# Graph edge aggregation, node MLP with residual, then slice attention

A Trainium2 kernel in raw Bass, and a series of changes to it. Each change is traced through the code, then its result is given.

Edge rows stream through a four-slot ring, and the tensor engine multiplies them with one-hot destination matrices to form sums over windows of 32 nodes; the vector engine adds each turned window into `agg` at a base loaded into a register. In the first 14 trips the node rows are normalised and sent through the node half of the first layer into `h1x`; in the last 11 trips `first_layer_edges` and `add_h1e` add the edge half of chunks 0 to 10, chunk by chunk, through PSUM banks 6 and 7. A conditional branch adds the edges that were left out when an edge lies outside its window. After the batches come two further MLP layers over 13 chunks, a second normalisation, and attention over softmax slice weights. Each engine runs its own instruction stream, and counting semaphores such as `win_psum`, `groups_added`, `h1e_psum` and `h1e_added` order all shared buffers and PSUM banks.

## The inputs

The reference program's inputs, by name, type and shape:

~~~text
x: float32 [6250, 256]
src: int32 [100000]
dst: int32 [100000]
edge_attr_256: float32 [100000, 256]
L0_gnn_W1: float32 [512, 256]
L0_gnn_b1: float32 [256]
L0_gnn_W2: float32 [256, 256]
L0_gnn_b2: float32 [256]
L0_gnn_W3: float32 [256, 256]
L0_gnn_b3: float32 [256]
L0_ffn_W_fx: float32 [256, 512]
L0_ffn_b_fx: float32 [512]
L0_ffn_W_x: float32 [256, 512]
L0_ffn_b_x: float32 [512]
L0_ffn_W_slice: float32 [64, 64]
L0_ffn_b_slice: float32 [64]
L0_ffn_W_q: float32 [64, 64]
L0_ffn_W_k: float32 [64, 64]
L0_ffn_W_v: float32 [64, 64]
L0_ffn_W_out: float32 [512, 256]
L0_ffn_b_out: float32 [256]
L0_ffn_temperature: float32 [1, 8, 1, 1]
~~~

## The kernel

This version passes the check below. Parts that the changes do not touch are left out, as marked.

~~~python
from contextlib import ExitStack
import concourse.bass as bass
from concourse import mybir
F32 = mybir.dt.float32
BF16 = mybir.dt.bfloat16
I32 = mybir.dt.int32
U16 = mybir.dt.uint16
ALU = mybir.AluOpType
ACT = mybir.ActivationFunctionType
AX = mybir.AxisListType
P = 128
UNROLL = 4
WINDOW = 32
CHUNK_GROUPS = 4
ROWS_PER_PART = 2
SUBTILES = CHUNK_GROUPS * ROWS_PER_PART
SUM_BANKS = (0, 1)
TURN_BANKS = (2, 3)
H1E_BANKS = (6, 7)
M_BANKS = (4, 6, 5, 7)
EPS_LN = 1e-5
EPS_NORM = 1e-5
CREDIT = 16
TWOS = 40
FOURS = 84
LAST_P = 112
X_TRIPS = 13
H1E_TRIP = 14
H1E_TILES = 11
def past(t, n):
    return not isinstance(t, int) or t >= n
def before(t, n):
    return not isinstance(t, int) or t < n
def sums_ahead(c, groups):
    if isinstance(c, int):
        return 2 * min(c, TWOS) + CHUNK_GROUPS * max(0, c - TWOS)
    return c * 2 if groups == 2 else c * CHUNK_GROUPS - 2 * TWOS
def run_batches(eng, step):
    def trip(i, groups, parts, what):
        for h in range(2):
            step(i * 2 + h, h, i, groups, parts, what)
    trip(0, 2, P, "x")
    trip(1, 2, P, "x")
    with eng.Fori(2, TWOS // UNROLL) as i:
        trip(i, 2, P, "x")
    with eng.Fori(TWOS // UNROLL, X_TRIPS - 1) as i:
        trip(i, 4, P, "x")
    trip(X_TRIPS - 1, 4, P, "x")
    trip(X_TRIPS, 4, P, "x")
    with eng.Fori(H1E_TRIP, FOURS // UNROLL) as i:
        trip(i, 4, P, "h1")
    with eng.Fori(FOURS // UNROLL, H1E_TRIP + H1E_TILES - 1) as i:
        trip(i, 4, LAST_P, "h1")
    trip(H1E_TRIP + H1E_TILES - 1, 4, LAST_P, "h1")
def run_steps(eng, step, total, peel_front, loop_trips):
    first = peel_front * UNROLL
    for t in range(first):
        step(t, t % UNROLL, t // UNROLL)
    with eng.Fori(peel_front, peel_front + loop_trips) as i:
        for s in range(UNROLL):
            step(i * UNROLL + s, s, i)
    for t in range((peel_front + loop_trips) * UNROLL, total):
        step(t, t % UNROLL, t // UNROLL)
def build(nc, x, dst, edges, w1, b1, w2, b2, w3, b3, w_fx, b_fx, w_x, b_x, w_slice, b_slice,
          w_q, w_k, w_v, w_out, b_out, temperature, out):
    N, F = x.shape
    E = edges.shape[0]
    KF = F // P
    H = temperature.shape[1]
    D, G = w_slice.shape
    S = H * G
    PAIRS = S // P
    TILES = -(-N // P)
    NPAD = TILES * P
    LAST_ROWS = N - (TILES - 1) * P
    CHUNK_EDGES = P * SUBTILES
    LAST_EDGES = LAST_P * SUBTILES
    LAST_GROUP = LAST_P * ROWS_PER_PART
    E_LAST = FOURS * CHUNK_EDGES
    CHUNKS = FOURS + -(-(E - E_LAST) // LAST_EDGES)
    FULL_CHUNKS = CHUNKS - 1
    E_TAIL = E_LAST + (FULL_CHUNKS - FOURS) * LAST_EDGES
    TAIL_WHOLE = (E - E_TAIL) // LAST_GROUP
    TAIL_GROUPS = TAIL_WHOLE + 1
    TAIL_PARTS = (E - E_TAIL - TAIL_WHOLE * LAST_GROUP) // ROWS_PER_PART
    FEW = CHUNKS - FOURS
    BATCHES = CHUNKS // 2
    X_PAIRS = (-(-N // P) - 1) // 2
    ALL_SUMS = 2 * TWOS + CHUNK_GROUPS * (FULL_CHUNKS - TWOS) + TAIL_GROUPS
    WIDE = 488
    WIDES = -(-(N + WINDOW) // WIDE)
    AGG = WIDE * WIDES
    CLEAR_A = KF * AGG * 5 // 8
    SCALE = float(D) ** -0.5
    assert F == KF * P and P == 2 * G and D == G and S == 512 and AGG >= N + WINDOW
    MLP_CHUNKS = (TILES - 1) // 4
# ... lines 97 to 99 left out
    with ExitStack() as ctx:
        def sb(name, shape, dt=F32):
            return ctx.enter_context(nc.sbuf_tensor(name, shape, dt))
        def sem(name):
            return ctx.enter_context(nc.semaphore(name))
# ... lines 105 to 117 left out
        def part(start, size):
            return ring_mem[:, start:start + size]
# ... lines 120 to 206 left out
        ps = ctx.enter_context(nc.psum_tensor("ps", [P, 8, 512], F32))
# ... lines 208 to 297 left out
        def words(v):
            return v.bitcast(U16).rearrange("p (n h) -> p h n", h=2)
        def tiles_of(t0, n):
            return x_sb[:, bass.ds(t0, n), :]
        @block.sync
        def _(sp):
            def chunk_rows(c, groups, parts):
                if parts == P:
                    rows = edges[bass.ds(c * CHUNK_EDGES, CHUNK_EDGES), :]
                else:
                    rows = edges[bass.ds(c * LAST_EDGES + (E_LAST - FOURS * LAST_EDGES), LAST_EDGES), :]
                return rows.rearrange("(g p k) f -> p g (k f)", g=groups, p=parts)
            def slot(s, groups, parts):
                return ring8[0:parts, s].rearrange("p (g k) f -> p g (k f)", g=groups)
            sp.dma_start(dst_one[0:TWOS, :], dst[0:TWOS * CHUNK_EDGES].rearrange("(c e) -> c e", e=CHUNK_EDGES)
                         ).then_inc(dst0_in, 16)
            def rest_of_dst():
                sp.dma_start(dst_two[0:FOURS - TWOS, :], dst[TWOS * CHUNK_EDGES:E_LAST].rearrange(
                    "(c e) -> c e", e=CHUNK_EDGES)).then_inc(dst_in, 16)
                sp.dma_start(dst_few[0:FEW - 1, 0:LAST_EDGES], dst[E_LAST:E_TAIL].rearrange(
                    "(c e) -> c e", e=LAST_EDGES)).then_inc(dst_in, 16)
                row = dst.rearrange("(a e) -> a e", a=1)
                tail = E - E_TAIL
                ends = TAIL_GROUPS * LAST_GROUP
                sp.dma_start(dst_few[FEW - 1:FEW, 0:tail], row[:, E_TAIL:E]).then_inc(dst_in, 16)
                sp.dma_start(dst_few[FEW - 1:FEW, tail:ends], row[:, E - (ends - tail):E]).then_inc(dst_in, 16)
                sp.dma_start(dst_few[FEW - 1:FEW, ends:LAST_EDGES], row[:, E - (LAST_EDGES - ends):E]).then_inc(dst_in, 16)
            def tail_chunk(s, done):
                whole = E_TAIL + TAIL_WHOLE * LAST_GROUP
                sp.dma_start(ring[0:LAST_P, s, 0:TAIL_WHOLE].rearrange("p g k f -> p g (k f)"),
                             edges[E_TAIL:whole, :].rearrange("(g p k) f -> p g (k f)", p=LAST_P,
                                                              k=ROWS_PER_PART)).then_inc(done, 16)
                sp.dma_start(ring[0:TAIL_PARTS, s, TAIL_WHOLE].rearrange("p k f -> p (k f)"),
                             edges[whole:E, :].rearrange("(p k) f -> p (k f)", k=ROWS_PER_PART)).then_inc(done, 16)
            def batch(b, h, i, groups, parts, what):
                for j in range(2):
                    c, s = b * 2 + j, h * 2 + j
                    if past(c, UNROLL):
                        sp.wait_ge(win_psum, c - (UNROLL - 1))
                    if before(c, FULL_CHUNKS):
                        sp.dma_start(slot(s, groups, parts), chunk_rows(c, groups, parts)).then_inc(edge_in[s], 16)
                    else:
                        tail_chunk(s, edge_in[s])
                    if isinstance(c, int) and c == 0:
                        rest_of_dst()
                if isinstance(b, int) and b == 1:
                    sp.wait_ge(x_clear, 1)
                    sp.dma_start(x_sb[0:LAST_ROWS, TILES - 1, :], x[(TILES - 1) * P:N, :]).then_inc(x_tail_in, 16)
                if what == "x" and before(b, X_PAIRS):
                    if past(b, 1):
                        sp.wait_ge(x_in, b * 16)
                    sp.dma_start(tiles_of(b * 2, 2),
                                 x[bass.ds(b * (2 * P), 2 * P), :].rearrange("(t p) f -> p t f", p=P)
                                 ).then_inc(x_in, 16)
                if isinstance(b, int) and b == X_PAIRS + 2:
                    sp.dma_start(w1b_sb, w1[F:2 * F, :].rearrange("(k p) n -> p k n", p=P)).then_inc(w1b_in, 16)
                    sp.dma_start(w2_sb, w2.rearrange("(k p) n -> p k n", p=P)).then_inc(w2_in, 16)
# ... lines 355 to 366 left out
            for hh in range(2):
                sp.dma_start(blk_s[hh * D:(hh + 1) * D, hh * G:(hh + 1) * G], w_slice).then_inc(fold_in, 16)
            sp.wait_ge(prep_v, 27)
            far = sp.value_load(far_i[0:1, 0:1], min_val=0, max_val=1)
            def reload(c, groups, parts):
                sp.wait_ge(gen_group, c + 1)
                sp.dma_start(slot(0, groups, parts), chunk_rows(c, groups, parts)).then_inc(gen_e_in, 16)
                if parts == P:
                    ids = dst[bass.ds(c * CHUNK_EDGES, CHUNK_EDGES)]
                else:
                    ids = dst[bass.ds(c * LAST_EDGES + (E_LAST - FOURS * LAST_EDGES), LAST_EDGES)]
                sp.dma_start(g_dst[0:parts, :].rearrange("p (g k) -> p g k", g=groups),
                             ids.rearrange("(g p k) -> p g k", g=groups, p=parts)).then_inc(gen_d_in, 16)
            def reload_last():
                whole = E_TAIL + TAIL_WHOLE * LAST_GROUP
                n = TAIL_WHOLE * ROWS_PER_PART
                sp.wait_ge(gen_group, FULL_CHUNKS + 1)
                tail_chunk(0, gen_e_in)
                sp.dma_start(g_dst[0:LAST_P, 0:n].rearrange("p (g k) -> p g k", k=ROWS_PER_PART),
                             dst[E_TAIL:whole].rearrange("(g p k) -> p g k", p=LAST_P, k=ROWS_PER_PART)
                             ).then_inc(gen_d_in, 16)
                sp.dma_start(g_dst[0:TAIL_PARTS, n:n + ROWS_PER_PART],
                             dst[whole:E].rearrange("(p k) -> p k", k=ROWS_PER_PART)).then_inc(gen_d_in, 16)
            with sp.If(far > 0):
                with sp.Fori(0, TWOS) as c:
# ... lines 392 to 408 left out
            def turn_tile(t, s, i):
                sp.wait_ge(split_ready, t + 1)
                sp.dma_start_transpose(sw_t[:, bass.ds(t, 1), :, :].rearrange("p t h (j n) -> p (t h j) n", n=P),
                                       halves[:, s % 2].rearrange("p h n -> p (h n)")).then_inc(turned[s % 2], 16)
# ... lines 413 to 425 left out
        def _(pool):
# ... lines 427 to 439 left out
            pool.wait_ge(x_clear, 1)
            pool.memset(rel[96:P, FOURS:CHUNKS, :], 0.0).then_inc(rel_clear, 1)
            pool.wait_ge(rel_clear, 1)
            for a, first in enumerate((TWOS, FOURS)):
                pool.iota(steps_of[:, a, :], [[UNROLL, H1E_TILES]], base=UNROLL * H1E_TRIP - first, channel_multiplier=-1,
                          allow_small_or_imprecise_dtypes=True).then_inc(lowest_ready, 1)
            pool.wait_ge(hot_ready, 1)
            pool.memset(big[:, CLEAR_A:KF * AGG], 0.0).then_inc(agg_clear, 1)
            pool.wait_ge(consts, 6)
            def rstd(mv, dest, n, ready, tiles_ready, step_sem, done, count):
                pool.wait_ge(ready, tiles_ready)
                pool.tensor_tensor(var_e[:, 0:n], mv, eps[:, 0:n], ALU.add).then_inc(step_sem, 1)
                pool.wait_ge(step_sem, count)
                pool.tensor_tensor(dest, var_e[:, 0:n], half[:, 0:n], ALU.pow).then_inc(done, 1)
            def ln_pair(i, n):
                pool.wait_ge(mv1_ready, i * 2 + n)
# ... lines 456 to 471 left out
            def add_b3(i, n):
                pool.tensor_tensor(tiles_of(i * 4, n), tiles_of(i * 4, n),
                                   b3_bc.unsqueeze(1).broadcast_to([P, n, F]), ALU.add).then_inc(xb3_ready, 1)
            def rstd_chunk(i, n):
                rstd(mv4[:, 0:n, 1], rstd2[:, bass.ds(i * 4, n)], n, mv2_ready, i * 4 + n, var2_ready,
                     rstd2_ready, i + 1)
# ... lines 478 to 497 left out
            def soft_step(t, s, i):
# ... lines 499 to 506 left out
                if past(t, 1) and before(t, TILES + 1):
                    pool.wait_ge(sw_ready, t)
                    pool.wait_ge(sw_summed, t)
                    pool.tensor_tensor(sw_sum, sw_sum, soft[:, (s - 1) % UNROLL, :], ALU.add).then_inc(sw_summed, 1)
            run_steps(pool, soft_step, TILES + 1, 1, (TILES - 1) // UNROLL - 1)
            pool.wait_ge(xn_used, TILES)
# ... lines 513 to 518 left out
            def residual(t, s, i):
                if past(t, UNROLL):
                    pool.wait_ge(y_ready, t - UNROLL + 1)
                pool.tensor_tensor(xo[:, s, :], x_sb[:, bass.ds(t, 1), :].rearrange("p a f -> p (a f)"),
                                   bout_bc, ALU.add).then_inc(xo_ready, 1)
            run_steps(pool, residual, TILES, 1, MLP_CHUNKS - 1)
        @block.scalar
        def _(act):
# ... lines 527 to 532 left out
            def norm_rows(i, n):
                act.wait_ge(rstd1_ready, i + 1)
                for a in range(n):
                    act.activation(xn[:, a, :], x_sb[:, bass.ds(i * 2 + a, 1), :].rearrange("p a f -> p (a f)"),
                                   ACT.Identity, bias=shift1[:, a:a + 1], scale=rstd1[:, a:a + 1]).then_inc(xn1_ready, 1)
            def copy_ln_t(i, n):
                act.wait_ge(ln_tp, i + 1)
                act.activation(ln_t[:, :, 0:n * P], ps[:, 4, :].rearrange("p (k c) -> p k c", k=KF)[:, :, 0:n * P],
                               ACT.Copy).then_inc(ln_t_ready, 1)
            def copy_h1x(i, n):
                for m in range(KF):
                    act.wait_ge(h1x_psum, i * 2 + (m + 1))
                    act.activation(h1x[:, m, bass.ds(i * 2 * P, n * P)], ps[:, 5 + m, 0:n * P],
                                   ACT.Identity, bias=b1_sb[:, m:m + 1]).then_inc(h1x_ready, 1)
            far_reg = []
            def evacuate(b, h, i, groups, parts, what):
# ... lines 549 to 551 left out
                if what == "x":
                    if past(b, 3):
                        copy_h1x(b - 3, 1 if isinstance(b, int) and b == X_PAIRS + 3 else 2)
                    if past(b, 2) and before(b, X_PAIRS + 3):
                        copy_ln_t(b - 2, 1 if isinstance(b, int) and b == X_PAIRS + 2 else 2)
                    if past(b, 1) and before(b, X_PAIRS + 1):
                        norm_rows(b - 1, 2)
                    if isinstance(b, int) and b == X_PAIRS + 1:
                        norm_rows(X_PAIRS, 1)
                if isinstance(b, int) and b == X_PAIRS + 3:
                    far_reg.append(act.value_load(far_i[0:1, 0:1], min_val=0, max_val=1))
            run_batches(act, evacuate)
            def relu_one(i, cols):
                act.wait_ge(h1e_added, i * 2 + 3)
                if past(i, 1):
                    act.wait_ge(l2_psum, i)
                act.activation(h1_t[:, :, 0:cols], h1x[:, :, bass.ds(i * 4 * P, cols)], ACT.Relu).then_inc(h1_ready, 1)
            def relu_two(i, cols, halves):
                act.wait_ge(l2_psum, i + 1)
                if past(i, 1):
                    act.wait_ge(l3_psum, i)
                for m in range(KF):
                    act.activation(h2_t[:, m, 0:cols], halves[m], ACT.Relu,
                                   bias=b2_sb[:, m:m + 1]).then_inc(h2_ready, 1)
            def l2_banks(parity):
                return [ps[:, 2 * parity + m, :] for m in range(KF)]
# ... lines 578 to 594 left out
            def copy_xn_t(t, b):
                act.wait_ge(tp_ready, t + 1)
                act.activation(xn_t[:, b], ps[:, 2 + b, 0:2 * P].rearrange("p (k n) -> p k n", k=KF),
                               ACT.Copy).then_inc(xn_t_ready, 1)
# ... lines 599 to 608 left out
                if before(t, TILES):
                    act.wait_ge(shifted, t + 1)
                    act.activation(soft[:, s, :], soft[:, s, :], ACT.Exp).then_inc(exp_ready, 1)
            relu_one(MLP_CHUNKS, P)
            relu_two(MLP_CHUNKS - 1, 4 * P, l2_banks((MLP_CHUNKS - 1) % 2))
            copy_xn_t(0, 0)
            relu_two(MLP_CHUNKS, P, [ps[:, 1, m * P:(m + 1) * P] for m in range(KF)])
            run_steps(act, soft_step, TILES + 2, 2, (TILES - 1) // UNROLL - 2)
            def merge_early(t):
                act.activation(words(early[:, t, :]), sw_t[:, t], ACT.Copy).then_inc(staged, 1)
            act.wait_ge(xn_used, TILES)
            act.activation(s_t[:, 1, :], ps[:, 5, :], ACT.Copy).then_inc(att_a, 1)
            act.wait_ge(biased, TILES)
# ... lines 622 to 658 left out
        def _(dve):
            done = [0]
            def then(ins):
                ins.then_inc(prep_v, 1)
                done[0] += 1
                return done[0]
            def one_hot(c, b):
                where = rel[:, bass.ds(c, 1), :].rearrange("p c t -> p (c t)")
                shape = [P, SUBTILES, WINDOW]
                dve.tensor_tensor(hot[:, b], iota_w[:, :].unsqueeze(1).broadcast_to(shape),
                                  where.unsqueeze(2).broadcast_to(shape), ALU.is_equal).then_inc(hot_ready, 1)
            def relative(rows, base, ids, to, low=None):
                n = base.shape[1]
                of = ids[0:rows, :].rearrange("c (g e) -> c g e", g=n)
                dve.wait_ge(prep_v, then(dve.tensor_reduce(base, of, AX.X, ALU.min)))
                low = 0.0 if low is None else lowest[0:rows, low:low + 1]
                dve.wait_ge(prep_v, then(dve.tensor_scalar(base, base, low, float(N), ALU.max, ALU.min)))
                for g in range(n):
                    made = then(dve.tensor_scalar(to[0:rows, 0:of.shape[1] * of.shape[2]].rearrange(
                        "c (g e) -> c g e", g=n)[:, g, :], of[:, g, :], base[:, g:g + 1], None, ALU.subtract))
                return made
            def into_table(c0, n, parts, bank):
                return then(dve.tensor_copy(rel[0:parts, c0:c0 + n, :],
                                            ps[0:parts, bank, 0:SUBTILES * n].rearrange("p (t c) -> p c t", c=n)))
            def into_bases(first, n, groups, bank, col):
                at = sums_ahead(first, groups)
                return then(dve.tensor_copy(
                    base_i[0:1, at:at + n * groups].rearrange("a (c g) -> a c g", g=groups),
                    ps[0:1, bank, col:col + n * groups].rearrange("a (g c) -> a c g", g=groups)))
# ... lines 688 to 693 left out
            dve.wait_ge(consts, 6)
            dve.tensor_scalar(row_ok[:, :], row_no[:, :], float(LAST_ROWS), None, ALU.is_lt).then_inc(groups_added, CREDIT)
            bases_one = into_bases(0, TWOS, 2, 7, 0)
            dve.wait_ge(lowest_ready, 2)
            dve.tensor_scalar(steps_of, steps_of, 0.0, float(UNROLL * P), ALU.is_le, ALU.mult).then_inc(lowest_ready, 1)
            dve.wait_ge(lowest_ready, 3)
            dve.tensor_reduce(lowest[:, :], steps_of, AX.X, ALU.add).then_inc(h1e_added, 1)
            dve.wait_ge(h1e_added, 1)
            dve.wait_ge(dst_in, 16 * 5)
            relative(FOURS - TWOS, base_two, dst_two, rel_two, 0)
            relative(FEW, base_few, dst_few[:, 0:LAST_EDGES], rel_few, 1)
            dve.wait_ge(agg_clear, 3)
            dve.wait_ge(prep_v, bases_one)
            def rest_of_table():
                dve.wait_ge(prep_t, 2)
                dve.wait_ge(rel_clear, 1)
                into_table(TWOS, FOURS - TWOS, P, 4)
                into_table(FOURS, FEW, LAST_P, 5)
                into_bases(TWOS, FOURS - TWOS, CHUNK_GROUPS, 5, 128)
                dve.wait_ge(prep_v, into_bases(FOURS, FEW, CHUNK_GROUPS, 5, 304))
                late = rel[:, TWOS:CHUNKS, :]
                dve.wait_ge(prep_v, then(dve.tensor_scalar(below, late, 0.0, 8192.0, ALU.is_lt, ALU.mult)))
                dve.wait_ge(prep_v, then(dve.tensor_tensor(late, late, below, ALU.add)))
                then(dve.tensor_reduce(far_one[:, :], rel[:, :, :].rearrange("p c t -> p (c t)"), AX.X, ALU.max))
            far_reg = []
            def far_flag():
                dve.wait_ge(prep_t, 3)
                dve.wait_ge(prep_v, then(dve.tensor_reduce(far_col[0:1, 0:1], ps[0:1, 7, 0:P], AX.X, ALU.max)))
                dve.wait_ge(prep_v, then(dve.tensor_scalar(far_i[0:1, 0:1], far_col[0:1, 0:1], float(WINDOW), None,
                                                           ALU.is_ge)))
                far_reg.append(dve.value_load(far_i[0:1, 0:1], min_val=0, max_val=1))
            base_regs = [dve.alloc_register(f"base{n}") for n in range(UNROLL * CHUNK_GROUPS)]
            base_of = [None] * len(base_regs)
            def norm_stats(i, a):
                dve.bn_stats(bn6[:, a, :], x_sb[:, bass.ds(i * 2 + a, 1), :].rearrange("p a f -> p (a f)")
                             ).then_inc(bn_done, 1)
            def norm_sums(i, n):
                dve.wait_ge(bn_done, i * 2 + n)
                dve.tensor_copy(carrier[:, :], bn6[:, 0, 0:1])
                for a in range(n):
                    dve.bn_aggr(mv1[:, a, :], bn6[:, a, :]).then_inc(mv1_ready, 1)
            def add_h1e(i, m, n=4, bank=None):
                at = ps[:, H1E_BANKS[m], 0:n * P] if bank is None else ps[:, bank + m, 0:n * P]
                cols = h1x[:, m, bass.ds(i * 4 * P, n * P)]
                dve.wait_ge(h1e_psum, i * 2 + (m + 1))
                dve.tensor_tensor(cols, cols, at, ALU.add).then_inc(h1e_added, 1)
            def batch(b, h, i, groups, parts, what):
                if isinstance(b, int) and b == 2:
                    rest_of_table()
                if before(b, BATCHES - 2):
                    dve.wait_ge(win_psum, b * 2 + 2)
                    for j in range(2):
                        one_hot(b * 2 + (UNROLL + j), h * 2 + j)
                if what == "h1":
                    if h == 0:
                        dve.wait_ge(h1x_ready, 2 * (X_PAIRS + 1))
                    add_h1e(i - H1E_TRIP, h)
                if h == 0:
                    n_regs = UNROLL * groups
                    dve.load(base_regs[0:n_regs], base_i[0:1, bass.ds(sums_ahead(b * 2, groups), n_regs)])
                    for n, r in enumerate(base_regs[0:n_regs]):
                        base_of[n] = dve.snap(r, min_val=0, max_val=N)
                dve.wait_ge(sums_ready, b + 1)
                turned_sums = ps[:, TURN_BANKS[h], :]
                for j in range(2):
                    c = b * 2 + j
                    for g in range(groups if before(c, FULL_CHUNKS) else TAIL_GROUPS):
                        dve.wait_ge(groups_added, sums_ahead(c, groups) + (CREDIT + g))
                        win = agg[:, :, bass.ds(base_of[(h * 2 + j) * groups + g], WINDOW)]
                        col, q = (0, j * 2 + g) if groups == 2 else (j * F, g)
                        found = turned_sums[:, col:col + F].rearrange("p (k n) -> p k n", k=KF)
                        dve.tensor_tensor(win, win, found[:, :, q * WINDOW:(q + 1) * WINDOW],
                                          ALU.add).then_inc(groups_added, 1)
                if isinstance(b, int) and b == 2:
                    far_flag()
                if what == "x" and before(b, X_PAIRS):
                    dve.wait_ge(x_in, b * 16 + 16)
                    for a in range(2):
                        norm_stats(b, a)
                    if past(b, 1):
                        dve.wait_ge(rstd1_ready, b)
                    norm_sums(b, 2)
                if isinstance(b, int) and b == X_PAIRS:
                    dve.wait_ge(x_tail_in, 16)
                    norm_stats(X_PAIRS, 0)
                    dve.wait_ge(rstd1_ready, X_PAIRS)
                    norm_sums(X_PAIRS, 1)
            run_batches(dve, batch)
            with dve.If(far_reg[0] > 0):
                dve.wait_ge(groups_added, CREDIT + ALL_SUMS)
                dve.memset(agg[:, :, 0:H1E_NODES], 0.0).then_inc(gen_h1, 1)
                for n in range(512 // WINDOW):
                    dve.tensor_scalar(g_iota[:, n * WINDOW:(n + 1) * WINDOW], iota_w[:, :], float(n * WINDOW), None,
                                      ALU.add).then_inc(gen_v, 1)
                dve.wait_ge(gen_h1, 1)
                dve.wait_ge(gen_v, 512 // WINDOW)
                dve.drain().then_inc(gen_group, 1)
                STEPS = 1 + WIDES
                PER_CHUNK = 3 + 2 * STEPS
                def far_chunk(c, steps):
                    ahead = c * PER_CHUNK + 512 // WINDOW
                    dve.wait_ge(gen_d_in, c * 16 + (16 if len(steps[1]) == UNROLL else 32))
                    dve.tensor_copy(g_abs, g_dst).then_inc(gen_v, 1)
                    dve.tensor_scalar(g_cov, rel[:, bass.ds(c, 1), :].rearrange("p c t -> p (c t)"),
                                      float(WINDOW), float(4 * AGG), ALU.is_lt, ALU.mult).then_inc(gen_v, 1)
                    dve.wait_ge(gen_v, ahead + 2)
                    dve.tensor_tensor(g_abs, g_abs, g_cov, ALU.add).then_inc(gen_v, 1)
                    for half_of, tiles in enumerate(steps):
                        made = half_of * WIDES
                        dve.wait_ge(gen_v, ahead + (3 + half_of * STEPS))
                        dve.tensor_scalar(g_win, g_abs, float(WIDE), None, ALU.add).then_inc(gen_v, 1)
                        with dve.Fori(0, WIDES) as w:
                            dve.wait_ge(gen_v, w + ahead + (4 + half_of * STEPS))
                            dve.tensor_scalar(g_win, g_win, float(WIDE), None, ALU.subtract).then_inc(gen_v, 1)
                            dve.wait_ge(gen_v, w + ahead + (5 + half_of * STEPS))
                            for t in tiles:
                                dve.tensor_scalar(g_hot[t % UNROLL], g_iota, g_win[:, t:t + 1], None,
                                                  ALU.is_equal).then_inc(gen_hot, 1)
                            dve.wait_ge(gen_sums, w + c * (2 * WIDES) + (made + 1))
                            view = agg[:, :, bass.ds(w * WIDE, WIDE)]
                            dve.tensor_tensor(view, view, ps[:, 0:2, 0:WIDE], ALU.add).then_inc(gen_added, 1)
                            dve.wait_ge(gen_added, w + c * (2 * WIDES) + (made + 1))
                    dve.memset(g_cov, 0.0).then_inc(gen_group, 1)
# ... lines 817 to 819 left out
                with dve.Fori(0, H1E_TILES) as i:
                    dve.wait_ge(gen_l1, i + 1)
                    cols = h1x[:, :, bass.ds(i * 4 * P, 4 * P)]
                    dve.tensor_tensor(cols, cols, ps[:, 6:8, :], ALU.add).then_inc(gen_h1, 1)
                dve.wait_ge(gen_h1, H1E_TILES + 1)
                dve.drain().then_inc(far_done, 1)
            def residual(i, n):
# ... lines 827 to 831 left out
                dve.tensor_tensor(rows, rows, ps[:, 4:6, :].rearrange("p b (t f) -> p (b t) f", f=F)[:, 0:n, :],
                                  ALU.add).then_inc(x2_ready, 1)
                dve.wait_ge(consts, 6)
                dve.wait_ge(x2_ready, i + 1)
# ... lines 836 to 842 left out
                dve.wait_ge(mv2_ready, i * 4 + n)
                dve.tensor_copy(mean2[:, bass.ds(i * 4, n)], mv4[:, 0:n, 0]).then_inc(mean2_ready, 1)
            def heads(v):
                return v.rearrange("p (h g) -> p h g", h=H)
            folded = [0]
            def fold_step(ins):
                ins.then_inc(fold_v, 1)
                folded[0] += 1
                return folded[0]
# ... lines 852 to 878 left out
            def soft_step(t, s, i):
# ... lines 880 to 885 left out
                if before(t, TILES):
                    dve.wait_ge(logits_ready, t + 1)
                    if past(t, UNROLL):
                        dve.wait_ge(split_ready, t - UNROLL + 1)
                        dve.wait_ge(xn_used, t - UNROLL + 1)
                        dve.wait_ge(sw_summed, t - UNROLL + 2)
                    dve.tensor_tensor(soft[:, s, :], ps[:, s % 2, :], c_bc, ALU.add).then_inc(biased, 1)
                    dve.wait_ge(biased, t + 1)
                    dve.tensor_reduce(mx[:, s, :], heads(soft[:, s, :]), AX.X, ALU.max).then_inc(max_ready, 1)
                if past(t, 1):
                    r = (s - 1) % UNROLL
                    dve.wait_ge(exp_ready, t)
                    dve.tensor_reduce(sm[:, r, :], heads(soft[:, r, :]), AX.X, ALU.add).then_inc(total_ready, 1)
                    dve.wait_ge(total_ready, t)
                    dve.reciprocal(rc[:, r, :], sm[:, r, :]).then_inc(recip_ready, 1)
# ... lines 901 to 914 left out
            def att_step(ins):
                ins.then_inc(att_v, 1)
                n_att[0] += 1
                return n_att[0]
            def by_pair(v):
                return v.rearrange("p (j g) -> p j g", j=PAIRS)
# ... lines 921 to 960 left out
            def finish(t, s, i):
                dve.wait_ge(y_psum, t + 1)
                dve.wait_ge(xo_ready, t + 1)
                if past(t, UNROLL):
                    dve.wait_ge(y_out[s // 2], i * 16)
                dve.tensor_tensor(o_sb[:, s, :], ps[:, s, 0:F], xo[:, s, :], ALU.add).then_inc(y_ready, 1)
            run_steps(dve, finish, TILES, 1, MLP_CHUNKS - 1)
        @block.tensor
        def _(pe):
            mm = nc.tensor.matmul
            tr = nc.tensor.transpose
            pe.wait_ge(consts, 6)
            def keep_busy(times, blocks, bank):
                for _ in range(times):
                    mm(ps[:, bank, 0:blocks * P].rearrange("p (a n) -> p a n", n=P), lhsT=ident[:, :],
                       rhs=ident[:, :].unsqueeze(1).broadcast_to([P, blocks, P]), start=True, stop=True)
            def into_columns(rows, groups, parts, of, bank):
                per = SUBTILES // groups
                by_tile = of[0:rows, 0:parts * SUBTILES].rearrange("c (g p k) -> c g k p", g=groups, p=parts)
# ... lines 980 to 982 left out
                return last
            def base_row(rows, base, bank, col):
                for g in range(base.shape[1]):
                    tr(ps[0:1, bank, col + g * rows:col + (g + 1) * rows], base[:, g:g + 1], ident[0:rows, 0:rows])
            def rest_of_table():
# ... lines 988 to 990 left out
                into_columns(FOURS - TWOS, CHUNK_GROUPS, P, rel_two, 4)
                into_columns(FEW, CHUNK_GROUPS, LAST_P, rel_few, 5).then_inc(prep_t, 1)
            def far_row():
                pe.wait_ge(prep_v, 25)
                tr(ps[0:1, 7, 0:P], far_one[:, 0:1], ident[:, :]).then_inc(prep_t, 1)
# ... lines 996 to 1000 left out
            def one_sum(b, h, j, g, t, q, col, parts, first, last):
                return mm(ps[q * WINDOW:(q + 1) * WINDOW, SUM_BANKS[h], col:col + F],
                          lhsT=hot[0:parts, h * 2 + j, t, :], rhs=ring8[0:parts, h * 2 + j, t, :], start=first, stop=last)
            def window_sums(b, h, i, groups, parts):
                per = SUBTILES // groups
                pe.wait_ge(hot_ready, b * 2 + 2)
                pe.wait_ge(edge_in[h * 2], i * 16 + 16)
                if groups == 2:
                    pe.wait_ge(edge_in[h * 2 + 1], i * 16 + 16)
                    for n in range(per):
                        for q in range(4):
                            last = one_sum(b, h, q // 2, q % 2, (q % 2) * per + n, q, 0, parts, n == 0, n == per - 1)
                    last.then_inc(win_psum, 2)
                    return
                for j in range(2):
                    tail = not before(b * 2 + j, FULL_CHUNKS)
                    if j == 1:
                        pe.wait_ge(edge_in[h * 2 + 1], i * 16 + (32 if tail else 16))
                    for n in range(per):
                        for g in range(TAIL_GROUPS if tail else groups):
                            rows = TAIL_PARTS if tail and g == TAIL_WHOLE else parts
                            last = one_sum(b, h, j, g, g * per + n, g, j * F, rows, n == 0, n == per - 1)
                    last.then_inc(win_psum, 1)
            def turn(b, h, groups):
                pe.wait_ge(win_ready, b + 1)
                if past(b, 2):
                    pe.wait_ge(groups_added, sums_ahead(b * 2 - 2, groups) + CREDIT)
                for n in range(groups // 2 * KF):
                    last = tr(ps[:, TURN_BANKS[h], n * P:(n + 1) * P], win_sb[:, h, n * P:(n + 1) * P], ident[:, :])
                last.then_inc(sums_ready, 1)
            def first_layer_edges(i, m, n=4, bank=None):
                to = ps[:, H1E_BANKS[m], 0:n * P] if bank is None else ps[:, bank + m, 0:n * P]
                for k in range(KF):
                    last = mm(to, lhsT=w1b_sb[:, k, m * P:(m + 1) * P], rhs=agg[:, k, bass.ds(i * 4 * P, n * P)],
                              start=(k == 0), stop=(k == KF - 1))
                return last
            def batch(b, h, i, groups, parts, what):
                window_sums(b, h, i, groups, parts)
                if isinstance(b, int) and b == 2:
                    pe.wait_ge(prep_v, 22)
                    pe.wait_ge(mlp_in, 16 * 3)
                if what == "x":
                    if past(b, 3):
                        first_layer_x(b - 3, 1 if isinstance(b, int) and b == X_PAIRS + 3 else 2)
                    if past(b, 2) and before(b, X_PAIRS + 3):
                        ln_transposes(b - 2, 1 if isinstance(b, int) and b == X_PAIRS + 2 else 2)
                else:
                    if h == 0:
                        pe.wait_ge(w1b_in, 16)
                        pe.wait_ge(h1x_ready, 2 * (X_PAIRS + 1))
                        pe.wait_ge(groups_added, sums_ahead(b * 2, groups) + CREDIT)
                    pe.wait_ge(h1e_added, (i - H1E_TRIP) * 2 + 1)
                    first_layer_edges(i - H1E_TRIP, h).then_inc(h1e_psum, 1)
                turn(b, h, groups)
                if isinstance(b, int) and b == 1:
                    rest_of_table()
                if isinstance(b, int) and b == 2:
                    far_row()
                if isinstance(b, int) and b == 3:
                    pe.wait_ge(prep_v, 27)
                    far_reg.append(pe.value_load(far_i[0:1, 0:1], min_val=0, max_val=1))
# ... lines 1062 to 1072 left out
                for m in range(KF):
                    for k in range(KF):
                        last = mm(ps[:, 5 + m, 0:n * P], lhsT=w1a_sb[:, k, m * P:(m + 1) * P],
                                  rhs=ln_t[:, k, 0:n * P], start=(k == 0), stop=(k == KF - 1))
                    last.then_inc(h1x_psum, 1)
            run_batches(pe, batch)
            def far_chunk(c, steps, parts):
                for half_of, tiles in enumerate(steps):
                    with pe.Fori(0, WIDES) as w:
                        pe.wait_ge(gen_e_in, c * 16 + (16 if len(steps[1]) == UNROLL else 32))
                        pe.wait_ge(gen_hot, w * len(tiles) + c * (2 * WIDES * UNROLL) + (
                            half_of * WIDES * UNROLL + len(tiles)))
                        for h in range(KF):
                            for t in tiles:
                                rows = parts[half_of]
                                last = mm(ps[:, h, 0:WIDE], lhsT=ring8[0:rows, 0, t, h * P:(h + 1) * P],
                                          rhs=g_hot[t % UNROLL][0:rows, 0:WIDE], start=(t == tiles[0]),
                                          stop=(t == tiles[-1]))
                        last.then_inc(gen_sums, 1)
            halves_of = [range(0, UNROLL), range(UNROLL, SUBTILES)]
            with pe.If(far_reg[0] > 0):
                with pe.Fori(0, FOURS) as c:
                    far_chunk(c, halves_of, (P, P))
                with pe.Fori(FOURS, FULL_CHUNKS) as c:
                    far_chunk(c, halves_of, (LAST_P, LAST_P))
                far_chunk(FULL_CHUNKS, [range(0, UNROLL), range(UNROLL, UNROLL + ROWS_PER_PART)], (LAST_P, TAIL_PARTS))
                pe.wait_ge(gen_group, CHUNKS + 1)
                with pe.Fori(0, H1E_TILES) as i:
                    pe.wait_ge(gen_h1, i + 1)
                    for m in range(KF):
                        last = first_layer_edges(i, m)
                    last.then_inc(gen_l1, 1)
            def layer2(i, cols, halves):
                pe.wait_ge(h1_ready, i + 1)
                if past(i, 2):
                    pe.wait_ge(h2_ready, i * 2 - 2)
                for m in range(KF):
                    for k in range(KF):
                        last = mm(halves[m], lhsT=w2_sb[:, k, m * P:(m + 1) * P],
                                  rhs=h1_t[:, k, 0:cols], start=(k == 0), stop=(k == KF - 1))
                last.then_inc(l2_psum, 1)
            def layer3(i, n):
                pe.wait_ge(h2_ready, i * 2 + 2)
                if past(i, 1):
                    pe.wait_ge(x2_ready, i)
                for a in range(n):
                    for k in range(KF):
                        last = mm(ps[:, 4 + a // 2, (a % 2) * F:(a % 2 + 1) * F],
                                  lhsT=h2_t[:, k, a * P:(a + 1) * P], rhs=w3_sb[:, k, :],
                                  start=(k == 0), stop=(k == KF - 1))
                last.then_inc(l3_psum, 1)
            def l2_banks(parity):
                return [ps[:, 2 * parity + m, :] for m in range(KF)]
            def fold_transposes():
                pe.wait_ge(wx_in, 16 * KF)
                pe.wait_ge(h1e_added, 2 * MLP_CHUNKS + 1)
                for k in range(KF):
                    for j in range(PAIRS):
                        last = tr(ps[:, 6 + k, j * P:(j + 1) * P], wx[k][:, j * P:(j + 1) * P], ident[:, :])
                last.then_inc(fold_t, 1)
            def fold_weights():
                pe.wait_ge(wx_ready, KF)
# ... lines 1135 to 1142 left out
                    last = mm(ps[:, 6, j * P:(j + 1) * P], lhsT=bx_rep[:, j, :], rhs=blk_s, start=True, stop=True)
                last.then_inc(fold_t, 1)
            pe.wait_ge(w2_in, 16)
            pe.wait_ge(groups_added, sums_ahead(CHUNKS - 2, CHUNK_GROUPS) + CREDIT)
            layer2(0, 4 * P, l2_banks(0))
            pe.wait_ge(groups_added, CREDIT + ALL_SUMS)
            pe.wait_ge(h1e_added, 2 * H1E_TILES + 1)
            for m in range(KF):
                first_layer_edges(MLP_CHUNKS - 1, m).then_inc(h1e_psum, 1)
            for m in range(KF):
                first_layer_edges(MLP_CHUNKS, m, n=1, bank=4).then_inc(h1e_psum, 1)
            layer2(1, 4 * P, l2_banks(1))
            pe.wait_ge(w3_in, 16)
            pe.wait_ge(h1e_added, 2 * (MLP_CHUNKS + 1) + 1)
            layer3(0, 4)
            fold_transposes()
            layer2(2, 4 * P, l2_banks(0))
            layer3(1, 4)
            fold_weights()
            layer2(3, 4 * P, l2_banks(1))
# ... lines 1163 to 1227 left out
            for n, bank in enumerate((0, 3, 7)):
                mm(ps[:, bank, 0:PAIRS * G], lhsT=wqkv[:, n, :], rhs=tok, start=True, stop=True).then_inc(att_p, 1)
            pe.wait_ge(att_a, 2)
            pe.wait_ge(att_v, 9)
# ... lines 1232 to 1264 left out
_INS = ['x', 'dst', 'edge_attr_256', 'L0_gnn_W1', 'L0_gnn_b1', 'L0_gnn_W2', 'L0_gnn_b2', 'L0_gnn_W3', 'L0_gnn_b3',
        'L0_ffn_W_fx', 'L0_ffn_b_fx', 'L0_ffn_W_x', 'L0_ffn_b_x', 'L0_ffn_W_slice', 'L0_ffn_b_slice',
        'L0_ffn_W_q', 'L0_ffn_W_k', 'L0_ffn_W_v', 'L0_ffn_W_out', 'L0_ffn_b_out', 'L0_ffn_temperature']
def kernel(**inputs):
# ... lines 1269 to 1273 left out
    args = [nc.dram_tensor(n, a.shape, mybir.dt.from_np(a.dtype), kind="ExternalInput").ap()
            for n, a in arrays.items()]
    out = nc.dram_tensor("result", inputs['x'].shape, F32, kind="ExternalOutput").ap()
# ... lines 1277 to 1279 left out
~~~

## The check

Each version is built for the chip and then run in the instruction-level simulator with its race detector on. The run must end, and the outputs must be finite and agree with the reference within bounds. A version can fail by a data race (a PSUM bank conflict among them), a semaphore race, a deadlock, NaN or inf, wrong values, a read of memory that it has not written, or a refusal by the build. The simulator fills memory that was never written with NaN and refuses most reads of bytes that still belong to an earlier tile.

## Change 1, to the kernel above

~~~diff
--- before.py
+++ after.py
@@ -562,7 +562,7 @@
                     far_reg.append(act.value_load(far_i[0:1, 0:1], min_val=0, max_val=1))
             run_batches(act, evacuate)
             def relu_one(i, cols):
-                act.wait_ge(h1e_added, i * 2 + 3)
+                act.wait_ge(h1e_added, i * 2 + 2)
                 if past(i, 1):
                     act.wait_ge(l2_psum, i)
                 act.activation(h1_t[:, :, 0:cols], h1x[:, :, bass.ds(i * 4 * P, cols)], ACT.Relu).then_inc(h1_ready, 1)
@@ -697,8 +697,8 @@
             dve.wait_ge(lowest_ready, 2)
             dve.tensor_scalar(steps_of, steps_of, 0.0, float(UNROLL * P), ALU.is_le, ALU.mult).then_inc(lowest_ready, 1)
             dve.wait_ge(lowest_ready, 3)
-            dve.tensor_reduce(lowest[:, :], steps_of, AX.X, ALU.add).then_inc(h1e_added, 1)
-            dve.wait_ge(h1e_added, 1)
+            dve.tensor_reduce(lowest[:, :], steps_of, AX.X, ALU.add).then_inc(lowest_ready, 1)
+            dve.wait_ge(lowest_ready, 4)
             dve.wait_ge(dst_in, 16 * 5)
             relative(FOURS - TWOS, base_two, dst_two, rel_two, 0)
             relative(FEW, base_few, dst_few[:, 0:LAST_EDGES], rel_few, 1)
@@ -1049,7 +1049,7 @@
                         pe.wait_ge(w1b_in, 16)
                         pe.wait_ge(h1x_ready, 2 * (X_PAIRS + 1))
                         pe.wait_ge(groups_added, sums_ahead(b * 2, groups) + CREDIT)
-                    pe.wait_ge(h1e_added, (i - H1E_TRIP) * 2 + 1)
+                    pe.wait_ge(h1e_added, (i - H1E_TRIP) * 2)
                     first_layer_edges(i - H1E_TRIP, h).then_inc(h1e_psum, 1)
                 turn(b, h, groups)
                 if isinstance(b, int) and b == 1:
@@ -1125,7 +1125,7 @@
                 return [ps[:, 2 * parity + m, :] for m in range(KF)]
             def fold_transposes():
                 pe.wait_ge(wx_in, 16 * KF)
-                pe.wait_ge(h1e_added, 2 * MLP_CHUNKS + 1)
+                pe.wait_ge(h1e_added, 2 * MLP_CHUNKS)
                 for k in range(KF):
                     for j in range(PAIRS):
                         last = tr(ps[:, 6 + k, j * P:(j + 1) * P], wx[k][:, j * P:(j + 1) * P], ident[:, :])
@@ -1146,14 +1146,14 @@
             pe.wait_ge(groups_added, sums_ahead(CHUNKS - 2, CHUNK_GROUPS) + CREDIT)
             layer2(0, 4 * P, l2_banks(0))
             pe.wait_ge(groups_added, CREDIT + ALL_SUMS)
-            pe.wait_ge(h1e_added, 2 * H1E_TILES + 1)
+            pe.wait_ge(h1e_added, 2 * H1E_TILES)
             for m in range(KF):
                 first_layer_edges(MLP_CHUNKS - 1, m).then_inc(h1e_psum, 1)
             for m in range(KF):
                 first_layer_edges(MLP_CHUNKS, m, n=1, bank=4).then_inc(h1e_psum, 1)
             layer2(1, 4 * P, l2_banks(1))
             pe.wait_ge(w3_in, 16)
-            pe.wait_ge(h1e_added, 2 * (MLP_CHUNKS + 1) + 1)
+            pe.wait_ge(h1e_added, 2 * (MLP_CHUNKS + 1))
             layer3(0, 4)
             fold_transposes()
             layer2(2, 4 * P, l2_banks(0))
~~~

The change makes the reduction into `lowest` increment `lowest_ready` instead of `h1e_added`, waits for `lowest_ready` at 4, and lowers the shown waits on `h1e_added` by one. Two things are to be checked: whether each lowered wait on `h1e_added` stands for the same finished `add_h1e` additions as before, and whether `lowest_ready` reaches 4 only once `lowest` is written.

In the kernel above the first increment of `h1e_added` is the reduction into `lowest`; each `add_h1e` stands behind `dve.wait_ge(h1e_added, 1)` on the same engine. A value k + 1 therefore meant k additions, ended in order, because VectorE's queue is strict FIFO (the Trainium skill, "PSUM — Partial Sum Buffer"). Without that increment k means the same k. Two additions per chunk give `i * 2 + 2` for chunks 0 to i, 22 for chunks 0 to 10, 24 for 0 to 11 and 26 for 0 to 12. In `batch`, `(i - H1E_TRIP) * 2` covers all earlier trips; at trip 14 it is 0, where the old 1 meant only the reduction, and `first_layer_edges` does not read `lowest`.

The two `pool.iota` calls raise `lowest_ready` to 2. The `tensor_scalar` waits for 2 and makes it 3; the reduction waits for 3 and makes it 4. Only the finished reduction can supply the fourth increment, so both `relative` calls that read `lowest` start after it is written.

Verdict: it passes the check.

Result: the version passed the check.

## Change 2, to the kernel above

~~~diff
--- before.py
+++ after.py
@@ -1049,7 +1049,7 @@
                         pe.wait_ge(w1b_in, 16)
                         pe.wait_ge(h1x_ready, 2 * (X_PAIRS + 1))
                         pe.wait_ge(groups_added, sums_ahead(b * 2, groups) + CREDIT)
-                    pe.wait_ge(h1e_added, (i - H1E_TRIP) * 2 + 1)
+                    pe.wait_ge(h1e_added, (i - H1E_TRIP) * 2)
                     first_layer_edges(i - H1E_TRIP, h).then_inc(h1e_psum, 1)
                 turn(b, h, groups)
                 if isinstance(b, int) and b == 1:
~~~

The change lowers by one the wait on `h1e_added` that precedes `first_layer_edges` in the tensor engine's `batch`, and leaves the increment from the `lowest` reduction in place. Two things are to be checked: whether the previous trip's `add_h1e` has read bank 6 before `m = 0` overwrites it, and whether the remaining waits, `groups_added` among them, order the same for bank 7 at `m = 1`.

The `lowest` reduction keeps its increment, so at trip i the value `(i - H1E_TRIP) * 2` stands for it and 2(i - 14) - 1 additions. The m = 0 addition of trip i - 1 has exactly that ordinal: at trip 15 the wait for 2 needs the reduction and `add_h1e(0, 0)`. Its read of bank 6 has ended when m = 0 overwrites the bank.

At m = 1 this count leaves out `add_h1e(i - 15, 1)`, the reader of bank 7. At `h == 0` of the same trip, however, the tensor engine has waited for `sums_ahead(b * 2, groups) + CREDIT`; with b = 30 that is 60 * 4 - 80 + 16 = 176, supplied by the last window addition of chunk 59. In batch 29 the vector engine runs `add_h1e(0, 1)` before the eight window additions of chunks 58 and 59, and its queue is strict FIFO (the Trainium skill, "PSUM — Partial Sum Buffer"). Bank 7 is free as well. At trip 14 no addition precedes, and `h1x_ready` at 50 covers the `copy_h1x` reads of bank 6.

Verdict: it passes the check.

Result: the version passed the check.

## Change 3, on top of change 1

~~~diff
--- before.py
+++ after.py
@@ -1153,7 +1153,7 @@
                 first_layer_edges(MLP_CHUNKS, m, n=1, bank=4).then_inc(h1e_psum, 1)
             layer2(1, 4 * P, l2_banks(1))
             pe.wait_ge(w3_in, 16)
-            pe.wait_ge(h1e_added, 2 * (MLP_CHUNKS + 1))
+            pe.wait_ge(h1e_added, 2 * (MLP_CHUNKS + 1) + 1)
             layer3(0, 4)
             fold_transposes()
             layer2(2, 4 * P, l2_banks(0))
~~~

The change raises by one the value of `h1e_added` that the tensor engine waits for before `layer3(0, 4)`. Two things are to be checked: whether the increments that the vector engine gives `h1e_added` over the whole kernel reach `2 * (MLP_CHUNKS + 1) + 1`, and whether all increments needed for that value can happen without tensor engine work placed after the wait.

In the version it starts from, the reduction into `lowest` increments `lowest_ready`, so `h1e_added` is raised by `add_h1e`, once per chunk and m. `MLP_CHUNKS` is 12; chunks 0 to 12 with two halves give 13 * 2 = 26. The new wait asks for 2 * 13 + 1 = 27.

Each addition waits for `h1e_psum` at `i * 2 + (m + 1)`. Above the wait the tensor engine has supplied 22 increments in the batches, two for `first_layer_edges(MLP_CHUNKS - 1, m)` and two for chunk 12: again 26. A 27th addition would need `h1e_psum` at 27, and the tensor engine can supply nothing more while it is held here.

The other engines stop behind it. The tensor engine waits for a count that the vector engine cannot give, so `layer3(0, 4)` never raises `l3_psum` from 0. On the scalar engine `relu_two` with i = 1 waits for `l3_psum` at 1 and parks. With `layer3` unissued, the second normalisation gets no rows either, and the kernel deadlocks.

Verdict: it deadlocks.

Result: the version deadlocked.

~~~text
DeadlockException: Deadlock detected!
simulate(): machine quiescent with 12 timeline(s) still parked — deadlock:
  The program has branches, so an instruction said to be still to come may never run.
  Core 0: PE is stuck at I-4991 (EventSemaphore, just before kernel.py:1120): h1e_added (Sem152) is 26 and must be >= 27. Everything found on this core that adds to it has run; DVE I-3486 (TensorTensor, kernel.py:739) is the last in program order.
  Core 0: PL is stuck at I-678 (TensorTensor, kernel.py:451): mv2_ready (Sem159) is 0 and must be >= 4. DVE I-3503 (BNStatsAggregate, kernel.py:842) would add 1, but comes 7 instructions after I-3494, where DVE is stuck; 20 more instructions would add to it.
[cut]
~~~

## Change 4, to the kernel above

~~~diff
--- before.py
+++ after.py
@@ -1125,7 +1125,7 @@
                 return [ps[:, 2 * parity + m, :] for m in range(KF)]
             def fold_transposes():
                 pe.wait_ge(wx_in, 16 * KF)
-                pe.wait_ge(h1e_added, 2 * MLP_CHUNKS + 1)
+                pe.wait_ge(h1e_added, 2 * MLP_CHUNKS)
                 for k in range(KF):
                     for j in range(PAIRS):
                         last = tr(ps[:, 6 + k, j * P:(j + 1) * P], wx[k][:, j * P:(j + 1) * P], ident[:, :])
@@ -1146,7 +1146,7 @@
             pe.wait_ge(groups_added, sums_ahead(CHUNKS - 2, CHUNK_GROUPS) + CREDIT)
             layer2(0, 4 * P, l2_banks(0))
             pe.wait_ge(groups_added, CREDIT + ALL_SUMS)
-            pe.wait_ge(h1e_added, 2 * H1E_TILES + 1)
+            pe.wait_ge(h1e_added, 2 * H1E_TILES)
             for m in range(KF):
                 first_layer_edges(MLP_CHUNKS - 1, m).then_inc(h1e_psum, 1)
             for m in range(KF):
~~~

The change lowers by one the waits on `h1e_added` in `fold_transposes` and before `first_layer_edges(MLP_CHUNKS - 1, m)`. Two things are to be checked: whether `add_h1e` for tile `H1E_TILES - 1` has read banks 6 and 7 before `first_layer_edges` overwrites them, and whether `add_h1e` for chunk `MLP_CHUNKS - 1` has read both banks before `fold_transposes` writes there.

Batch 49 is trip 24 with h = 1, and there the vector engine runs `add_h1e(i - H1E_TRIP, h)`, which is tile 10 with m = 1, before the window additions of chunks 98 and 99. The lowered value 22 counts the `lowest` reduction and 21 additions, so it ends with tile 10, m = 0, the reader of bank 6. The line just above it is `pe.wait_ge(groups_added, CREDIT + ALL_SUMS)`, a count that includes the last window addition of chunk 99. The vector queue is strict FIFO, so the m = 1 read of bank 7 has ended too when `first_layer_edges` writes both banks.

In `fold_transposes` the value 24 counts the reduction and 23 additions, which leaves out chunk 11 with m = 1. The call stands after `pe.wait_ge(h1e_added, 2 * (MLP_CHUNKS + 1) + 1)` on the same engine. That wait is for 27: the reduction and all 26 additions, among them numbers 23 and 24 for chunk 11. Both reads of banks 6 and 7 are over before the first transpose issues.

Verdict: it passes the check.

Result: the version passed the check.

## Change 5, to the kernel above

~~~diff
--- before.py
+++ after.py
@@ -1146,7 +1146,7 @@
             pe.wait_ge(groups_added, sums_ahead(CHUNKS - 2, CHUNK_GROUPS) + CREDIT)
             layer2(0, 4 * P, l2_banks(0))
             pe.wait_ge(groups_added, CREDIT + ALL_SUMS)
-            pe.wait_ge(h1e_added, 2 * H1E_TILES + 1)
+            pe.wait_ge(h1e_added, 2 * H1E_TILES)
             for m in range(KF):
                 first_layer_edges(MLP_CHUNKS - 1, m).then_inc(h1e_psum, 1)
             for m in range(KF):
~~~

The change lowers by one the wait on `h1e_added` that stands before `first_layer_edges(MLP_CHUNKS - 1, m)`. Two things are to be checked: whether the wait for `groups_added` at `CREDIT + ALL_SUMS` is met only after the `add_h1e` of tile `H1E_TILES - 1` with `m = 1`, and whether that addition has finished reading bank 7 before `first_layer_edges` writes it.

`ALL_SUMS` counts every window addition: `2 * TWOS` for the first chunks, `CHUNK_GROUPS` for each one up to chunk 98, and `TAIL_GROUPS` for chunk 99. `CREDIT` covers the 16 added with `row_ok`. The sum is reached only by the last window addition of chunk 99, in batch 49. That batch is trip 24 with h = 1, where the vector engine's `batch` calls `add_h1e(i - H1E_TRIP, h)`, tile 10 with m = 1, ahead of its loop over the windows of chunks 98 and 99. The `groups_added` wait therefore stands for more than this addition.

The addition into `h1x` reads bank 7 and is followed in a strict FIFO queue by those window additions, each of which waits for the increment of the one before it. Increments fire on completion, so the final count means that the bank 7 read is done. Bank 6 is covered twice: 22 is the `lowest` reduction and 21 additions, ending with tile 10, m = 0. `first_layer_edges(MLP_CHUNKS - 1, m)` then writes banks that no one reads.

Verdict: it passes the check.

Result: the version passed the check.

## Change 6, on top of change 1

~~~diff
--- before.py
+++ after.py
@@ -1029,7 +1029,7 @@
                     last = tr(ps[:, TURN_BANKS[h], n * P:(n + 1) * P], win_sb[:, h, n * P:(n + 1) * P], ident[:, :])
                 last.then_inc(sums_ready, 1)
             def first_layer_edges(i, m, n=4, bank=None):
-                to = ps[:, H1E_BANKS[m], 0:n * P] if bank is None else ps[:, bank + m, 0:n * P]
+                to = ps[:, H1E_BANKS[m], 0:n * P] if bank is None else ps[:, bank, m * P:m * P + n * P]
                 for k in range(KF):
                     last = mm(to, lhsT=w1b_sb[:, k, m * P:(m + 1) * P], rhs=agg[:, k, bass.ds(i * 4 * P, n * P)],
                               start=(k == 0), stop=(k == KF - 1))
~~~

The change makes `first_layer_edges`, when given a `bank`, write both values of `m` into that one bank at column `m * P` instead of into bank `bank + m`. Two things are to be checked: whether `add_h1e` reads the `m = 1` result where it is now written, and whether the `m = 1` matmuls and the `m = 0` read by `add_h1e` never access bank 4 at the same time.

For chunk 12 the tensor engine calls `first_layer_edges(MLP_CHUNKS, m, n=1, bank=4)`. Now m = 0 fills bank 4, columns 0 to 127, and m = 1 fills bank 4, columns 128 to 255. `add_h1e` still forms `ps[:, bank + m, 0:n * P]`, so its m = 1 operand is bank 5, which this chunk no longer writes. That is a fault in the values, but this read needs `h1e_psum` at 26.

The m = 0 addition is released earlier. It waits for `12 * 2 + 1`, or 25: 22 from the batches, two for chunk 11 and one for chunk 12 with m = 0. The loop over m has no wait inside, so the tensor engine goes on to the m = 1 matmuls in bank 4 while the vector engine reads columns 0 to 127 of that bank. Both use partitions 0 to 127.

Nothing orders the two. Disjoint columns do not help: the Trainium skill, "PSUM — Partial Sum Buffer", says that two engines on one bank and quadrant collide whatever bytes they touch. This is a data race.

Verdict: it fails with a data race.

Result: the version failed with a data race.

~~~text
PsumBankConflict: PSUM bank conflict (core 0): DVE READ(ps) and the earlier PE WRITE(ps) both use PSUM bank 4, partitions 0-31, and nothing orders them: the earlier instruction is PE instruction #1249 and engine DVE is only synchronized with PE instructions through #1247. Two engines may not access one 2048-byte PSUM bank within the same 32-partition quadrant at the same time, reads included and whether or not their bytes overlap (here partitions 0-127 on PE and 0-127 on DVE): the bank is one single-ported RAM per partition and the hardware does not arbitrate. On trn2 the NEFF runs to completion and NRT reports TRAINIUM_NC_ERROR_TYPE_PSUM_COLLISION (NRT_EXEC_COMPLETED_WITH_ERR, code 1004), a colliding read can return corrupted data and a colliding Activation or DVE write is mostly dropped; measured for every pairing of a PE write, an Activation read or write and a DVE read or write in one block, clean across quadrants and across banks. Order the two with a semaphore wait, or put them on different banks. (neuron-cc's scheduler fences such pairs, in a pass concourse does not run; Tile serializes the accesses to each PSUM bank.)
[cut]
~~~

## Change 7, on top of change 1

~~~diff
--- before.py
+++ after.py
@@ -1125,7 +1125,7 @@
                 return [ps[:, 2 * parity + m, :] for m in range(KF)]
             def fold_transposes():
                 pe.wait_ge(wx_in, 16 * KF)
-                pe.wait_ge(h1e_added, 2 * MLP_CHUNKS)
+                pe.wait_ge(h1e_added, 2 * MLP_CHUNKS + 1)
                 for k in range(KF):
                     for j in range(PAIRS):
                         last = tr(ps[:, 6 + k, j * P:(j + 1) * P], wx[k][:, j * P:(j + 1) * P], ident[:, :])
~~~

The change raises by one the value of `h1e_added` that `fold_transposes` waits for. Two things are to be checked: whether `h1e_added` reaches `2 * MLP_CHUNKS + 1` without tensor engine work that comes after this wait, and whether every `add_h1e` read of banks 6 and 7 has ended when the transposes of `wx` write those banks.

In the version it starts from, `h1e_added` counts only `add_h1e`, two per chunk, so `2 * MLP_CHUNKS + 1` is 25 and means the additions up to chunk 12 with m = 0. `fold_transposes()` is called right after `layer3(0, 4)`, and in front of that stands `pe.wait_ge(h1e_added, 2 * (MLP_CHUNKS + 1))`, a wait for 26. The matmuls that release these 26 additions are all issued above it: 22 in the batches, then `first_layer_edges` for chunk 11 and for chunk 12, two each. The counter is not lowered in between, so 25 is already met when the tensor engine arrives and no later work of its own is needed.

The transposes write `ps[:, 6 + k, ...]`, banks 6 and 7. `add_h1e` reads those banks through `H1E_BANKS[m]` for chunks 0 to 11, which are additions 1 to 24. Chunk 12 goes through `bank=4`, so banks 4 and 5. A count of 25, in the vector engine's FIFO order, includes all 24 reads, and banks 6 and 7 are free when `wx` is transposed.

Verdict: it passes the check.

Result: the version passed the check.
